# A change to a kernel

A Trainium2 kernel in Tile for eight cores. Each change is traced through the code before it is run; then its result is given, and at the end why.

## The inputs

From the reference program:

~~~python
kernel_name = 'mk_seq_preln_d1_jaxref_r4_7fe4c6'
~~~

The reference program's inputs, by name, type and shape, before any split over the cores:

~~~text
L0_attn_x: bfloat16 [2, 4096, 256]
L0_attn_ln1_g: bfloat16 [256]
L0_attn_ln1_b: bfloat16 [256]
L0_attn_wq: bfloat16 [256, 256]
L0_attn_wk: bfloat16 [256, 256]
L0_attn_wv: bfloat16 [256, 256]
L0_attn_wo: bfloat16 [256, 256]
L0_attn_ln2_g: bfloat16 [256]
L0_attn_ln2_b: bfloat16 [256]
L0_attn_w1: bfloat16 [256, 1024]
L0_attn_w2: bfloat16 [1024, 256]
L0_ffn_CB: bfloat16 [256, 256]
L0_ffn_SCB: bfloat16 [256]
L0_ffn_bias: bfloat16 [256]
~~~

## The kernel

This version passes the check below.

~~~python
import ml_dtypes
import numpy as np
from concourse import bass, mybir
from concourse.libnrt import ArmIdentity
from concourse.replica_groups import get_dma_mask_from_physical
BF = mybir.dt.bfloat16
F32 = mybir.dt.float32
I8 = mybir.dt.int8
AF = mybir.ActivationFunctionType
OP = mybir.AluOpType
ET = mybir.EngineType
EPS = 1e-5
def input_shard_spec():
    return {"L0_attn_x": ("core_a", ("core_b", "hbm"), None)}
def _target(arm, rank):
    base = arm.logical - arm.logical % 8
    for k in range(128):
        a = ArmIdentity(k, n=128)
        if a.logical == base + rank:
            return a.pa
    raise AssertionError
def _consts():
    ident = np.eye(128, dtype=np.float32)
    p = np.arange(128)
    blk = (p[:, None] // 16 == p[None, :] // 16).astype(np.float32)
    return np.concatenate([ident, blk], axis=1).astype(ml_dtypes.bfloat16)
def kernel(tc, ins, outs):
    nc = tc.nc
    x = ins["L0_attn_x"]
    out = outs[0]
    NT = 8
    CHUNKS = [(0, 1), (1, 2), (3, 2), (5, 2), (7, 1)]
    NCH = len(CHUNKS)
    table = nc.inline_tensor(_consts())
    with (
        tc.sbuf_pool(name="const", bufs=1) as cp,
        tc.sbuf_pool(name="act", bufs=1) as ap,
        tc.sbuf_pool(name="work", bufs=3) as wp,
        tc.psum_pool(name="ps", bufs=2) as pp,
    ):
        def mm_tile(shape, name, dt=F32):
            return pp.tile(shape, dt, name=name, tag="mm", bufs=3)
        def tp_tile(name):
            return pp.tile([128, 1024], BF, name=name, tag="tp", bufs=2)
        def ff_tile(shape, name):
            return pp.tile(shape, F32, name=name, tag="ff", bufs=3)
        kvf = [cp.tile([128, 132], F32, name=f"kvx{i}") for i in range(4)]
        kvx = [t[:, 0:128].bitcast(BF) for t in kvf]
        recv = [cp.tile([128, 7, n, 256], BF, name=f"recv{i}") for i, (t0, n) in enumerate(CHUNKS)]
        xt = ap.tile([128, NT, 256], BF, name="xt")
        xv = x[0].rearrange("(p t) d -> p t d", p=128)
        cb = cp.tile([128, 256], BF, name="cbf")
        ident = cb[:, 0:128]
        blkm = cb[:, 128:256]
        vec = cp.tile([4, 128], BF, name="vec")
        vec2 = cp.tile([6, 128], BF, name="vec2")
        brow = cp.tile([128, 256], BF, name="brow")
        ones = cp.tile([128, 512], BF, name="ones")
        mhalf = cp.tile([128, 16], F32, name="mhalf")
        cst = cp.tile([128, 3], F32, name="cst")
        brows = cp.tile([128, 512], BF, name="brows")
        cols = cp.tile([128, 4], F32, name="cols")
        b1b = cp.tile([128, 2], BF, name="b1b")
        g2b = cp.tile([128, 4], F32, name="g2b")
        scbs = cp.tile([128, 2], F32, name="scbs")
        mv = ap.tile([128, NT, 2], F32, name="mv1")
        lg = ap.tile([128, NT], F32, name="lg")
        r01 = ap.tile([128, NT], F32, name="r01")
        tw = ap.tile([128, NT], F32, name="tw")
        rr = ap.tile([128, NT], F32, name="rr")
        shift = ap.tile([128, NT], F32, name="shift")
        n1 = ap.tile([128, NT, 256], BF, name="n1")
        uT = ap.tile([128, 2, 1024], BF, name="uT")
        phk = ap.tile([128, NT, 256], BF, name="phk")
        phq = ap.tile([128, 2, 1024], BF, name="phq")
        phn = ap.tile([128, 2, 1024], BF, name="phn")
        Gs = ap.tile([128, 2, 256], BF, name="Gs")
        bv = cp.tile([128, 2], F32, name="bv")
        Bm = cp.tile([128, 2, 128], BF, name="Bm")
        Qs = cp.tile([128, 2, 256], F32, name="Qs")
        cws = cp.tile([128, 2, 256], BF, name="cws")
        cT = cp.tile([128, 2, 256], BF, name="cT")
        zall = ap.tile([128, 2], F32, name="zall")
        z2 = ap.tile([128, 2], F32, name="z2")
        zblk = ap.tile([128, 2, 128], BF, name="zblk")
        Ps = ap.tile([128, 2, 256], BF, name="Ps")
        def loadw(name, kc, n, eng):
            t = cp.tile([128, kc, n], BF, name="w_" + name)
            eng.dma_start(out=t[:], in_=ins[name][:].rearrange("(c p) n -> p c n", p=128))
            return t
        def loadv(v, i, name):
            nc.gpsimd.dma_start(out=v[2 * i:2 * i + 2, :], in_=ins[name][:].rearrange("(c d) -> c d", c=2))
        def stats1(c):
            stats(xt[:, 2 * c:2 * c + 2, :], mv[:, 2 * c:2 * c + 2, :], 2)
        def lnexp(c):
            s = slice(2 * c, 2 * c + 2)
            nc.scalar.activation(lg[:, s], mv[:, s, 1], AF.Ln, bias=cst[:, 0:1], scale=1.0 + EPS)
            nc.scalar.activation(r01[:, s], lg[:, s], AF.Exp, scale=-0.5)
        def norm1(c):
            for t in (2 * c, 2 * c + 1):
                nc.vector.tensor_scalar(n1[:, t, :], xt[:, t, :], mv[:, t, 0:1], r01[:, t:t + 1], op0=OP.subtract, op1=OP.mult)
        tps = {}
        kps = {}
        eks = {}
        def trans1(c):
            tp = tp_tile("tp")
            tps[c] = tp[:, 0:512].rearrange("p (h n) -> p h n", h=2)
            for i in range(2):
                for h in range(2):
                    nc.tensor.transpose(tps[c][:, h, 128 * i:128 * i + 128], n1[:, 2 * c + i, 128 * h:128 * h + 128], ident)
        def evac1(c):
            nc.scalar.copy(uT[:, :, 256 * c:256 * c + 256], tps[c])
        def kmm(c):
            kp = mm_tile([128, 2, 256], "kp")
            kps[c] = kp
            for i in range(2):
                for h in range(2):
                    nc.tensor.matmul(kp[:, i, :], uT[:, h, 256 * c + 128 * i:256 * c + 128 * i + 128], gwk[:, h, :], start=(h == 0), stop=False)
                nc.tensor.matmul(kp[:, i, :], ones[:, 0:128], brows[:, 0:256], start=False, stop=True)
        def kexp(c):
            eks[c] = wp.tile([128, 2, 256], BF, name="ek")
            nc.scalar.activation(eks[c][:], kps[c][:], AF.Exp, bias=cst[:, 2:3])
        def kphi(c):
            nc.vector.scalar_tensor_tensor(phk[:, 2 * c:2 * c + 2, :], kps[c][:], 1.0, eks[c][:], op0=OP.max, op1=OP.min)
        def gmm(c):
            for t in (2 * c, 2 * c + 1):
                for h in range(2):
                    nc.tensor.matmul(G[h][:], n1[:, t, 128 * h:128 * h + 128], phk[:, t, :], start=(t == 0), stop=(t == NT - 1))
        qps, eqs = {}, {}
        def qmm(n, m):
            qp = mm_tile([128, 512], "qp")
            qps[n, m] = qp
            for h in range(2):
                nc.tensor.matmul(qp[:], gwq[:, h, 128 * m:128 * m + 128], uT[:, h, 512 * n:512 * n + 512], start=(h == 0), stop=False)
            nc.tensor.matmul(qp[:], brows[:, 256 + 128 * m:384 + 128 * m], ones[:, 0:512], start=False, stop=True)
        def qexp(n, m):
            eqs[n, m] = wp.tile([128, 512], BF, name="eq")
            nc.scalar.activation(eqs[n, m][:], qps[n, m][:], AF.Exp, bias=cst[:, 2:3])
        def qphi(n, m):
            nc.vector.scalar_tensor_tensor(phq[:, m, 512 * n:512 * n + 512], qps[n, m][:], 1.0, eqs[n, m][:], op0=OP.max, op1=OP.min)
        dps, rds = {}, {}
        def denmm(n, c):
            dps[n, c] = mm_tile([128, 512], "dp")
            nc.tensor.matmul(dps[n, c][:], zblk[:, c, :], phq[:, c, 512 * n:512 * n + 512], start=True, stop=True)
        def denact(n):
            ld = [wp.tile([128, 512], F32, name=f"ld{c}") for c in range(2)]
            for c in range(2):
                nc.scalar.activation(ld[c][:], dps[n, c][:], AF.Ln, bias=cst[:, 1:2])
            for c in range(2):
                rds[n, c] = wp.tile([128, 512], BF, name=f"rd{c}")
                nc.scalar.activation(rds[n, c][:], ld[c][:], AF.Exp, scale=-1.0)
        def denmul(n, c):
            nc.vector.tensor_tensor(phn[:, c, 512 * n:512 * n + 512], phq[:, c, 512 * n:512 * n + 512], rds[n, c][:], op=OP.mult)
        S = [dict() for _ in range(NCH)]
        def stats(src, dst, n):
            st = [wp.tile([128, 6], F32, name=f"st{i}") for i in range(n)]
            for i in range(n):
                nc.vector.bn_stats(st[i][:], src[:, i, :])
            for i in range(n):
                nc.vector.bn_aggr(dst[:, i, :], st[i][:])
        def rstd(mv_t, n):
            e = wp.tile([128, n], F32, name=f"e{n}")
            r = wp.tile([128, n], F32, name=f"r{n}")
            nc.gpsimd.tensor_scalar(e[:], mv_t[:, :, 1], EPS, None, op0=OP.add)
            nc.gpsimd.tensor_tensor(r[:], e[:], mhalf[:, 0:n], op=OP.pow)
            return r
        def ymm(c):
            t0, n = CHUNKS[c]
            yp = mm_tile([128, n, 256], "yp")
            S[c]["yp"] = yp
            for i in range(n):
                t = t0 + i
                for h in range(2):
                    nc.tensor.matmul(yp[:, i, :], phn[:, h, 128 * t:128 * t + 128], Ps[:, h, :], start=(h == 0), stop=(h == 1))
        def x2(c):
            t0, n = CHUNKS[c]
            yp = S[c]["yp"]
            S[c]["x2"] = x2_ = wp.tile([128, n, 256], BF, name=f"x2_{n}")
            S[c]["m2"] = m2 = wp.tile([128, n, 2], F32, name=f"m2_{n}")
            for i in range(n):
                t = t0 + i
                nc.vector.scalar_tensor_tensor(x2_[:, i, :], xt[:, t, :], rr[:, t:t + 1], yp[:, i, :], op0=OP.mult, op1=OP.add)
            stats(x2_, m2, n)
        def pool2(c):
            t0, n = CHUNKS[c]
            S[c]["r2"] = rstd(S[c]["m2"], n)
            S[c]["sx"] = sx = wp.tile([128, n, 256], BF, name=f"sx_{n}")
            nc.gpsimd.tensor_tensor(sx[:], S[c]["x2"][:], xt[:, t0:t0 + n, :], op=OP.add)
        def norm2(c):
            t0, n = CHUNKS[c]
            S[c]["n2"] = n2 = wp.tile([128, n, 256], BF, name=f"n2_{n}")
            for i in range(n):
                nc.vector.tensor_scalar(n2[:, i, :], S[c]["x2"][:, i, :], S[c]["m2"][:, i, 0:1], S[c]["r2"][:, i:i + 1], op0=OP.subtract, op1=OP.mult)
        def transn(c, key):
            t0, n = CHUNKS[c]
            tp = tp_tile("tpn")
            v = tp[:, 0:256 * n].rearrange("p (h n) -> p h n", h=2)
            S[c]["tp" + key] = v
            for i in range(n):
                for h in range(2):
                    nc.tensor.transpose(v[:, h, 128 * i:128 * i + 128], S[c][key][:, i, 128 * h:128 * h + 128], ident)
        def evach(c):
            t0, n = CHUNKS[c]
            S[c]["hT"] = hT = wp.tile([128, 2, 128 * n], BF, name=f"hT_{n}")
            for h in range(2):
                nc.scalar.activation(hT[:, h, :], S[c]["tpn2"][:, h, :], AF.Identity, bias=g2b[:, 2 + h:3 + h], scale=g2b[:, h:h + 1])
        def groups(c):
            return 2 * CHUNKS[c][1]
        def ff1(c, g):
            t0, n = CHUNKS[c]
            per = 4 // n
            hT = S[c]["hT"]
            fp = ff_tile([128, per, 128 * n], "fp")
            S[c]["fp", g] = fp
            for j in range(per):
                f = g * per + j
                for h in range(2):
                    nc.tensor.matmul(fp[:, j, :], w1[:, h, 128 * f:128 * f + 128], hT[:, h, :], start=(h == 0), stop=(h == 1))
        def quant(c, g):
            t0, n = CHUNKS[c]
            per = 4 // n
            if g % 2 == 0:
                S[c]["qi"] = wp.tile([128, 2 * per, 128 * n], I8, name=f"qi_{n}")
            u = g % 2
            nc.vector.tensor_scalar(S[c]["qi"][:, u * per:u * per + per, :], S[c]["fp", g][:], 127.0, -128.0, op0=OP.min, op1=OP.max)
        def gelu(c, g2):
            t0, n = CHUNKS[c]
            per = 4 // n
            if g2 == 0:
                S[c]["ge"] = wp.tile([128, 8, 128 * n], BF, name=f"ge_{n}", bufs=2)
            nc.scalar.activation(S[c]["ge"][:, 2 * g2 * per:2 * (g2 + 1) * per, :], S[c]["qi"][:], AF.Gelu_apprx_tanh, scale=0.1)
        def ff2(c):
            t0, n = CHUNKS[c]
            S[c]["x4p"] = x4p = mm_tile([128, n, 256], "x4p")
            ge = S[c]["ge"]
            for i in range(n):
                nc.tensor.matmul(x4p[:, i, :], ident, S[c]["sx"][:, i, :], start=True, stop=False)
                for f in range(8):
                    nc.tensor.matmul(x4p[:, i, :], ge[:, f, 128 * i:128 * i + 128], w2[:, f, :], start=False, stop=(f == 7))
        def evac4(c):
            t0, n = CHUNKS[c]
            S[c]["x4"] = wp.tile([128, n, 256], BF, name=f"x4_{n}")
            nc.scalar.copy(S[c]["x4"][:], S[c]["x4p"][:])
        def stats4(c):
            t0, n = CHUNKS[c]
            S[c]["m3"] = m3 = wp.tile([128, n, 2], F32, name=f"m3_{n}")
            stats(S[c]["x4"], m3, n)
        def pool4(c):
            n = CHUNKS[c][1]
            S[c]["r3"] = rstd(S[c]["m3"], n)
            S[c]["x4b"] = wp.tile([128, n, 256], BF, name=f"x4b_{n}")
            nc.gpsimd.tensor_tensor(S[c]["x4b"][:], S[c]["x4"][:], brow[:].unsqueeze(1).to_broadcast([128, n, 256]), op=OP.add)
        def norm3(c):
            t0, n = CHUNKS[c]
            S[c]["n3"] = n3 = wp.tile([128, n, 256], BF, name=f"n3_{n}")
            for i in range(n):
                nc.vector.tensor_scalar(n3[:, i, :], S[c]["x4"][:, i, :], S[c]["m3"][:, i, 0:1], S[c]["r3"][:, i:i + 1], op0=OP.subtract, op1=OP.mult)
        def evaca(c):
            t0, n = CHUNKS[c]
            S[c]["aT"] = aT = wp.tile([128, 2, 128 * n], BF, name=f"aT_{n}")
            nc.scalar.copy(aT[:], S[c]["tpn3"])
        def cbmm(c):
            t0, n = CHUNKS[c]
            S[c]["op"] = op_ = mm_tile([128, n, 256], "op_")
            for i in range(n):
                nc.tensor.matmul(op_[:, i, :], ident, S[c]["x4b"][:, i, :], start=True, stop=False)
                for h in range(2):
                    nc.tensor.matmul(op_[:, i, :], S[c]["aT"][:, h, 128 * i:128 * i + 128], cT[:, h, :], start=False, stop=(h == 1))
        def evaco(c):
            t0, n = CHUNKS[c]
            S[c]["ot"] = ot = wp.tile([128, n, 256], BF, name=f"ot_{n}")
            for i in range(n):
                nc.scalar.activation(ot[:, i, :], S[c]["op"][:, i, :], AF.Identity, bias=shift[:, t0 + i:t0 + i + 1])
        ov = out[:].rearrange("b s d -> (b s) d").rearrange("(r p t) d -> p r t d", r=8, p=128)
        def send(cc, c):
            t0, n = CHUNKS[c]
            ts = slice(t0, t0 + n)
            ot = S[c]["ot"]
            for arm in tc.SwitchCoreId([ET.Pool, ET.SP], n=128):
                rank = arm.logical % 8
                if rank == 0:
                    nc.sync.dma_start(out=ov[:, 0, ts, :], in_=ot[:])
                    cc.wait_inc(cc.sems[1 + c], 3 * 16 + 4 * 8, acquire=[recv[c][:]])
                    nc.sync.dma_start(out=ov[:, 1:8, ts, :], in_=recv[c][:])
                else:
                    pa = _target(arm, 0)
                    cc.remote_dma(recv[c][:, rank - 1, :, :], ot[:], remote_sem=cc.sems[1 + c], pid=pa.pnc, routing_id=pa.rid,
                                  dma_engine_mask=get_dma_mask_from_physical(arm.pa.phys, pa.phys))
        with tc.manual_schedule():
            for i in range(2):
                nc.sync.dma_start(out=xt[:, 2 * i:2 * i + 2, :], in_=xv[:, 2 * i:2 * i + 2, :])
            nc.scalar.dma_start(out=cb[:], in_=table[:])
            wk = loadw("L0_attn_wk", 2, 256, nc.scalar)
            nc.scalar.preload_act_table_set("natural_log_exp_and_others")
            for i in range(2, 4):
                nc.sync.dma_start(out=xt[:, 2 * i:2 * i + 2, :], in_=xv[:, 2 * i:2 * i + 2, :])
            loadv(vec, 0, "L0_attn_ln1_g")
            loadv(vec, 1, "L0_attn_ln1_b")
            for i, n in enumerate(("L0_attn_ln2_g", "L0_attn_ln2_b", "L0_ffn_SCB")):
                loadv(vec2, i, n)
            nc.gpsimd.dma_start(out=brow[:], in_=ins["L0_ffn_bias"][:].unsqueeze(0).to_broadcast([128, 256]))
            wv = loadw("L0_attn_wv", 2, 256, nc.sync)
            wq = loadw("L0_attn_wq", 2, 256, nc.sync)
            wo = loadw("L0_attn_wo", 2, 256, nc.sync)
            cw = loadw("L0_ffn_CB", 2, 256, nc.sync)
            w1 = loadw("L0_attn_w1", 2, 1024, nc.sync)
            w2 = loadw("L0_attn_w2", 8, 256, nc.sync)
            gwk = cp.tile([128, 2, 256], BF, name="gwk")
            gwv = cp.tile([128, 2, 256], BF, name="gwv")
            gwq = cp.tile([128, 2, 256], BF, name="gwq")
            nc.vector.memset(cst[:, 0:1], EPS * EPS)
            nc.vector.memset(cst[:, 1:2], 1e-6)
            nc.vector.memset(cst[:, 2:3], -1.0)
            nc.vector.memset(ones[:], 1.0)
            nc.vector.memset(mhalf[:], -0.5)
            nc.vector.memset(brows[:], 0.0)
            nc.vector.memset(brows[0:2, :], 1.0)
            wps = mm_tile([128, 512], "wps")
            for _ in range(9):
                nc.tensor.matmul(wps[:], ones[:, 0:128], ones[:], start=True, stop=True)
            stats1(0)
            lnexp(0)
            stats1(1)
            norm1(0)
            trans1(0)
            vps = ff_tile([128, 512], "vps").bitcast(BF)
            nc.tensor.transpose(vps[:, 0:4], vec[:], ident[0:4, 0:4])
            nc.vector.tensor_copy(cols[:], vps[:, 0:4])
            nc.vector.tensor_copy(b1b[:], cols[:, 2:4])
            lnexp(1)
            bkp = mm_tile([1, 256], "bkp")
            for h in range(2):
                nc.tensor.matmul(bkp[:], b1b[:, h:h + 1], wk[:, h, :], start=(h == 0), stop=(h == 1))
            for c in range(2):
                nc.scalar.activation(gwk[:, c, :], wk[:, c, :], AF.Identity, scale=cols[:, c:c + 1])
            evac1(0)
            nc.scalar.copy(brows[0:1, 0:256], bkp[:])
            for c in range(2):
                nc.gpsimd.tensor_scalar(gwv[:, c, :], wv[:, c, :], cols[:, c:c + 1], None, op0=OP.mult)
            for c in range(2):
                nc.gpsimd.tensor_scalar(gwq[:, c, :], wq[:, c, :], cols[:, c:c + 1], None, op0=OP.mult)
            norm1(1)
            stats1(2)
            trans1(1)
            lnexp(2)
            evac1(1)
            kmm(0)
            kexp(0)
            norm1(2)
            stats1(3)
            trans1(2)
            lnexp(3)
            evac1(2)
            kmm(1)
            kexp(1)
            G = [ff_tile([128, 256], "G0"), ff_tile([128, 256], "G1")]
            norm1(3)
            kphi(0)
            trans1(3)
            evac1(3)
            kmm(2)
            kexp(2)
            gmm(0)
            kphi(1)
            kmm(3)
            kexp(3)
            gmm(1)
            kphi(2)
            bqp = ff_tile([128, 512], "bqp")
            for h in range(2):
                nc.tensor.matmul(bqp[0:1, 0:256], b1b[:, h:h + 1], wq[:, h, :], start=(h == 0), stop=(h == 1))
            nc.scalar.copy(brows[0:1, 256:512], bqp[0:1, 0:256])
            gmm(2)
            qmm(0, 0)
            kphi(3)
            qexp(0, 0)
            gmm(3)
            zp = ff_tile([128, 2], "zp")
            for h in range(2):
                for t in range(NT):
                    nc.tensor.matmul(zp[:, h:h + 1], phk[:, t, 128 * h:128 * h + 128], ones[:, 0:1], start=(t == 0), stop=(t == NT - 1))
            nc.vector.tensor_copy(Gs[:, 0, :], G[0][:])
            nc.scalar.copy(Gs[:, 1, :], G[1][:])
            nc.vector.tensor_copy(kvf[0][:, 128:130], zp[:])
            qmm(0, 1)
            kvp = mm_tile([128, 2, 128], "kvp")
            for c in range(2):
                for h in range(2):
                    nc.tensor.matmul(kvp[:, c, :], gwv[:, h, 128 * c:128 * c + 128], Gs[:, h, 128 * c:128 * c + 128], start=(h == 0), stop=(h == 1))
            for c in range(2):
                nc.vector.tensor_tensor(kvx[0][:, 128 * c:128 * c + 128], kvp[:, c, :], blkm, op=OP.mult)
            nc.gpsimd.tensor_scalar(tw[:], mv[:, :, 1], EPS, None, op0=OP.add)
            nc.gpsimd.tensor_tensor(rr[:], tw[:], mhalf[:, 0:NT], op=OP.pow)
        cm = tc.collective(
            replica_groups=[list(range(8))],
            shared_outs=[t[:] for t in kvf[1:]] + [t[:] for t in recv],
            sems=1 + NCH,
        )
        with cm as cc:
            for arm in tc.SwitchCoreId([ET.Pool], n=128):
                rank = arm.logical % 8
                dsts = []
                for d in (1, 2, 3):
                    pa = _target(arm, rank ^ d)
                    dsts.append(bass.Dst(kvf[d][:, 0:130], rid=pa.rid, pnc=pa.pnc, write_sem=cc.sems[0].sem))
                cc.remote_dma_fused([bass.RemoteDMATransfer(dma_engine_mask=0xFFFF, srcs=[kvf[0][:, 0:130]], dsts=dsts)])
            cc.wait_inc(cc.sems[0], 48, acquire=[t[:] for t in kvf[1:]])
            with tc.manual_schedule():
                qphi(0, 0)
                qexp(0, 1)
                qmm(1, 0)
                qexp(1, 0)
                qphi(0, 1)
                bvp = ff_tile([128, 512], "bvp")
                for m in range(2):
                    for h in range(2):
                        nc.tensor.matmul(bvp[:, m:m + 1], wv[:, h, 128 * m:128 * m + 128], b1b[:, h:h + 1], start=(h == 0), stop=(h == 1))
                vps2 = bvp.bitcast(BF)
                nc.tensor.transpose(vps2[:, 128:134], vec2[:], ident[0:6, 0:6])
                qmm(1, 1)
                qexp(1, 1)
                nc.vector.tensor_copy(bv[:], bvp[:, 0:2])
                nc.vector.tensor_scalar(g2b[:], vps2[:, 128:132], 10.0, None, op0=OP.mult)
                nc.vector.tensor_scalar(scbs[:], vps2[:, 132:134], 1.0 / 127.0, None, op0=OP.mult)
                for c in range(2):
                    nc.vector.tensor_scalar(Bm[:, c, :], blkm, bv[:, c:c + 1], None, op0=OP.mult)
                Qp = ff_tile([128, 2, 256], "Qp")
                for c in range(2):
                    nc.tensor.matmul(Qp[:, c, :], Bm[:, c, :], wo[:, c, :], start=True, stop=True)
                nc.scalar.copy(Qs[:], Qp[:])
                qphi(1, 0)
                for c in range(2):
                    nc.gpsimd.tensor_scalar(cws[:, c, :], cw[:, c, :], scbs[:, c:c + 1], None, op0=OP.mult)
                nc.vector.scalar_tensor_tensor(shift[:], mv[:, :, 0], -1.0, rr[:], op0=OP.mult, op1=OP.mult)
                zs = [t[:, 128:130] for t in kvf]
                nc.vector.tensor_tensor(zall[:], zs[0], zs[1], op=OP.add)
                nc.vector.tensor_tensor(z2[:], zs[2], zs[3], op=OP.add)
                nc.vector.tensor_tensor(zall[:], zall[:], z2[:], op=OP.add)
                for c in range(2):
                    nc.vector.tensor_scalar(zblk[:, c, :], blkm, zall[:, c:c + 1], None, op0=OP.mult)
                qphi(1, 1)
                denmm(0, 0)
                denmm(0, 1)
                denact(0)
                Pp = ff_tile([128, 2, 256], "Pp")
                for c in range(2):
                    for r in range(4):
                        nc.tensor.matmul(Pp[:, c, :], kvx[r][:, 128 * c:128 * c + 128], wo[:, c, :], start=(r == 0), stop=(r == 3))
                for c in range(2):
                    nc.vector.scalar_tensor_tensor(Ps[:, c, :], Qs[:, c, :], zall[:, c:c + 1], Pp[:, c, :], op0=OP.mult, op1=OP.add)
                denmul(0, 0)
                denmul(0, 1)
                ymm(0)
                denmm(1, 0)
                denmm(1, 1)
                x2(0)
                pool2(0)
                denact(1)
                denmul(1, 0)
                denmul(1, 1)
                norm2(0)
                transn(0, "n2")
                evach(0)
                cps = tp_tile("cps")[:, 0:512].rearrange("p (h n) -> p h n", h=2)
                for h in range(2):
                    for c in range(2):
                        nc.tensor.transpose(cps[:, h, 128 * c:128 * c + 128], cws[:, c, 128 * h:128 * h + 128], ident)
                nc.scalar.copy(cT[:], cps)
            for c in range(NCH + 2):
                a, b, d = c + 1, c - 1, c - 2
                A, M, B, D = a < NCH, c < NCH, 0 <= b < NCH, 0 <= d < NCH
                with tc.manual_schedule():
                    if A:
                        ymm(a)
                        x2(a)
                        pool2(a)
                    half = groups(c) // 2 if M else 0
                    if M:
                        for g in range(half):
                            ff1(c, g)
                    if D:
                        transn(d, "n3")
                        evaca(d)
                    if M:
                        for g in range(half):
                            quant(c, g)
                            if g % 2:
                                gelu(c, g // 2)
                    if A:
                        norm2(a)
                    if B:
                        ff2(b)
                        evac4(b)
                    if D:
                        cbmm(d)
                    if A:
                        transn(a, "n2")
                    if B:
                        stats4(b)
                        pool4(b)
                    if D:
                        evaco(d)
                    if A:
                        evach(a)
                    if M:
                        for g in range(half, groups(c)):
                            ff1(c, g)
                        for g in range(half, groups(c)):
                            quant(c, g)
                            if g % 2:
                                gelu(c, g // 2)
                    if B:
                        norm3(b)
                if D:
                    send(cc, d)
~~~

## The check

Each version is built for the chip and then run in the instruction-level simulator with its race detector on. The run must end, and the outputs must be finite and agree with the reference within bounds. A version can fail by a data race, a semaphore race, a deadlock, NaN or inf, wrong values, a read of memory that it has not written, or a refusal by the build. The simulator fills memory that was never written with NaN and refuses most reads of bytes that still belong to an earlier tile. Tile gives a tile its slot at its first write; tiles of one tag take their slots in the order in which the code first writes them, while other ready work may be reordered; a deadlock over slots is found when the kernel is built.

## Change 1, to the kernel above

~~~diff
--- before.py
+++ after.py
@@ -44,8 +44,9 @@
             return pp.tile([128, 1024], BF, name=name, tag="tp", bufs=2)
         def ff_tile(shape, name):
             return pp.tile(shape, F32, name=name, tag="ff", bufs=3)
-        kvf = [cp.tile([128, 132], F32, name=f"kvx{i}") for i in range(4)]
-        kvx = [t[:, 0:128].bitcast(BF) for t in kvf]
+        kvmine = cp.tile([128, 132], F32, name="kvmine")
+        kvall = cp.tile([128, 3, 132], F32, name="kvall")
+        kvx = [kvmine[:, 0:128].bitcast(BF)] + [kvall[:, i, 0:128].bitcast(BF) for i in range(3)]
         recv = [cp.tile([128, 7, n, 256], BF, name=f"recv{i}") for i, (t0, n) in enumerate(CHUNKS)]
         xt = ap.tile([128, NT, 256], BF, name="xt")
         xv = x[0].rearrange("(p t) d -> p t d", p=128)
@@ -57,7 +58,7 @@
         brow = cp.tile([128, 256], BF, name="brow")
         ones = cp.tile([128, 512], BF, name="ones")
         mhalf = cp.tile([128, 16], F32, name="mhalf")
-        cst = cp.tile([128, 3], F32, name="cst")
+        cst = cp.tile([128, 4], F32, name="cst")
         brows = cp.tile([128, 512], BF, name="brows")
         cols = cp.tile([128, 4], F32, name="cols")
         b1b = cp.tile([128, 2], BF, name="b1b")
@@ -79,6 +80,7 @@
         Bm = cp.tile([128, 2, 128], BF, name="Bm")
         Qs = cp.tile([128, 2, 256], F32, name="Qs")
         cws = cp.tile([128, 2, 256], BF, name="cws")
+        cm_ = cp.tile([128, 2], F32, name="cm_")
         cT = cp.tile([128, 2, 256], BF, name="cT")
         zall = ap.tile([128, 2], F32, name="zall")
         z2 = ap.tile([128, 2], F32, name="z2")
@@ -139,18 +141,21 @@
         def qphi(n, m):
             nc.vector.scalar_tensor_tensor(phq[:, m, 512 * n:512 * n + 512], qps[n, m][:], 1.0, eqs[n, m][:], op0=OP.max, op1=OP.min)
         dps, rds = {}, {}
-        def denmm(n, c):
-            dps[n, c] = mm_tile([128, 512], "dp")
-            nc.tensor.matmul(dps[n, c][:], zblk[:, c, :], phq[:, c, 512 * n:512 * n + 512], start=True, stop=True)
-        def denact(n):
-            ld = [wp.tile([128, 512], F32, name=f"ld{c}") for c in range(2)]
+        def denmm(k):
+            t0, n = CHUNKS[k]
+            dps[k] = ff_tile([128, 2, 128 * n], "dp")
             for c in range(2):
-                nc.scalar.activation(ld[c][:], dps[n, c][:], AF.Ln, bias=cst[:, 1:2])
-            for c in range(2):
-                rds[n, c] = wp.tile([128, 512], BF, name=f"rd{c}")
-                nc.scalar.activation(rds[n, c][:], ld[c][:], AF.Exp, scale=-1.0)
-        def denmul(n, c):
-            nc.vector.tensor_tensor(phn[:, c, 512 * n:512 * n + 512], phq[:, c, 512 * n:512 * n + 512], rds[n, c][:], op=OP.mult)
+                nc.tensor.matmul(dps[k][:, c, :], zblk[:, c, :], phq[:, c, 128 * t0:128 * (t0 + n)], start=True, stop=True)
+        def denact(k):
+            t0, n = CHUNKS[k]
+            ld = wp.tile([128, 2, 128 * n], F32, name=f"ld{n}")
+            nc.scalar.activation(ld[:], dps[k][:], AF.Ln, bias=cst[:, 1:2])
+            rds[k] = ap.tile([128, 2, 128 * n], BF, name=f"rd{k}")
+            nc.scalar.activation(rds[k][:], ld[:], AF.Exp, scale=-1.0)
+        def denmul(k):
+            t0, n = CHUNKS[k]
+            ts = slice(128 * t0, 128 * (t0 + n))
+            nc.vector.tensor_tensor(phn[:, :, ts], phq[:, :, ts], rds[k][:], op=OP.mult)
         S = [dict() for _ in range(NCH)]
         def stats(src, dst, n):
             st = [wp.tile([128, 6], F32, name=f"st{i}") for i in range(n)]
@@ -181,9 +186,16 @@
                 t = t0 + i
                 nc.vector.scalar_tensor_tensor(x2_[:, i, :], xt[:, t, :], rr[:, t:t + 1], yp[:, i, :], op0=OP.mult, op1=OP.add)
             stats(x2_, m2, n)
+        def rstd_act(c):
+            n = CHUNKS[c][1]
+            e = wp.tile([128, n], F32, name=f"e{n}")
+            S[c]["r2"] = r = wp.tile([128, n], F32, name=f"r{n}")
+            nc.scalar.activation(e[:], S[c]["m2"][:, :, 1], AF.Ln, bias=cst[:, 3:4])
+            nc.scalar.activation(r[:], e[:], AF.Exp, scale=-0.5)
         def pool2(c):
             t0, n = CHUNKS[c]
-            S[c]["r2"] = rstd(S[c]["m2"], n)
+            if "r2" not in S[c]:
+                S[c]["r2"] = rstd(S[c]["m2"], n)
             S[c]["sx"] = sx = wp.tile([128, n, 256], BF, name=f"sx_{n}")
             nc.gpsimd.tensor_tensor(sx[:], S[c]["x2"][:], xt[:, t0:t0 + n, :], op=OP.add)
         def norm2(c):
@@ -248,29 +260,25 @@
         def pool4(c):
             n = CHUNKS[c][1]
             S[c]["r3"] = rstd(S[c]["m3"], n)
-            S[c]["x4b"] = wp.tile([128, n, 256], BF, name=f"x4b_{n}")
-            nc.gpsimd.tensor_tensor(S[c]["x4b"][:], S[c]["x4"][:], brow[:].unsqueeze(1).to_broadcast([128, n, 256]), op=OP.add)
-        def norm3(c):
-            t0, n = CHUNKS[c]
-            S[c]["n3"] = n3 = wp.tile([128, n, 256], BF, name=f"n3_{n}")
-            for i in range(n):
-                nc.vector.tensor_scalar(n3[:, i, :], S[c]["x4"][:, i, :], S[c]["m3"][:, i, 0:1], S[c]["r3"][:, i:i + 1], op0=OP.subtract, op1=OP.mult)
+            t0 = CHUNKS[c][0]
+            S[c]["x4b"] = wp.tile([128, n, 256], F32, name=f"x4b_{n}")
+            for i in range(n):
+                nc.gpsimd.scalar_tensor_tensor(S[c]["x4b"][:, i, :], S[c]["x4"][:, i, :], shift[:, t0 + i:t0 + i + 1], brow[:], op0=OP.add, op1=OP.add)
         def evaca(c):
             t0, n = CHUNKS[c]
             S[c]["aT"] = aT = wp.tile([128, 2, 128 * n], BF, name=f"aT_{n}")
-            nc.scalar.copy(aT[:], S[c]["tpn3"])
+            nc.scalar.copy(aT[:], S[c]["tpx4"])
         def cbmm(c):
             t0, n = CHUNKS[c]
             S[c]["op"] = op_ = mm_tile([128, n, 256], "op_")
             for i in range(n):
-                nc.tensor.matmul(op_[:, i, :], ident, S[c]["x4b"][:, i, :], start=True, stop=False)
-                for h in range(2):
-                    nc.tensor.matmul(op_[:, i, :], S[c]["aT"][:, h, 128 * i:128 * i + 128], cT[:, h, :], start=False, stop=(h == 1))
+                for h in range(2):
+                    nc.tensor.matmul(op_[:, i, :], S[c]["aT"][:, h, 128 * i:128 * i + 128], cT[:, h, :], start=(h == 0), stop=(h == 1))
         def evaco(c):
             t0, n = CHUNKS[c]
             S[c]["ot"] = ot = wp.tile([128, n, 256], BF, name=f"ot_{n}")
             for i in range(n):
-                nc.scalar.activation(ot[:, i, :], S[c]["op"][:, i, :], AF.Identity, bias=shift[:, t0 + i:t0 + i + 1])
+                nc.vector.scalar_tensor_tensor(ot[:, i, :], S[c]["op"][:, i, :], S[c]["r3"][:, i:i + 1], S[c]["x4b"][:, i, :], op0=OP.mult, op1=OP.add)
         ov = out[:].rearrange("b s d -> (b s) d").rearrange("(r p t) d -> p r t d", r=8, p=128)
         def send(cc, c):
             t0, n = CHUNKS[c]
@@ -279,7 +287,6 @@
             for arm in tc.SwitchCoreId([ET.Pool, ET.SP], n=128):
                 rank = arm.logical % 8
                 if rank == 0:
-                    nc.sync.dma_start(out=ov[:, 0, ts, :], in_=ot[:])
                     cc.wait_inc(cc.sems[1 + c], 3 * 16 + 4 * 8, acquire=[recv[c][:]])
                     nc.sync.dma_start(out=ov[:, 1:8, ts, :], in_=recv[c][:])
                 else:
@@ -318,43 +325,44 @@
             wps = mm_tile([128, 512], "wps")
             for _ in range(9):
                 nc.tensor.matmul(wps[:], ones[:, 0:128], ones[:], start=True, stop=True)
+            nc.vector.memset(cst[:, 3:4], EPS)
             stats1(0)
             lnexp(0)
             stats1(1)
+            lnexp(1)
             norm1(0)
             trans1(0)
             vps = ff_tile([128, 512], "vps").bitcast(BF)
             nc.tensor.transpose(vps[:, 0:4], vec[:], ident[0:4, 0:4])
+            stats1(2)
             nc.vector.tensor_copy(cols[:], vps[:, 0:4])
+            evac1(0)
+            lnexp(2)
+            norm1(1)
             nc.vector.tensor_copy(b1b[:], cols[:, 2:4])
-            lnexp(1)
+            for c in range(2):
+                nc.vector.tensor_scalar(gwk[:, c, :], wk[:, c, :], cols[:, c:c + 1], None, op0=OP.mult)
+            trans1(1)
             bkp = mm_tile([1, 256], "bkp")
             for h in range(2):
                 nc.tensor.matmul(bkp[:], b1b[:, h:h + 1], wk[:, h, :], start=(h == 0), stop=(h == 1))
-            for c in range(2):
-                nc.scalar.activation(gwk[:, c, :], wk[:, c, :], AF.Identity, scale=cols[:, c:c + 1])
-            evac1(0)
             nc.scalar.copy(brows[0:1, 0:256], bkp[:])
             for c in range(2):
                 nc.gpsimd.tensor_scalar(gwv[:, c, :], wv[:, c, :], cols[:, c:c + 1], None, op0=OP.mult)
             for c in range(2):
                 nc.gpsimd.tensor_scalar(gwq[:, c, :], wq[:, c, :], cols[:, c:c + 1], None, op0=OP.mult)
-            norm1(1)
-            stats1(2)
-            trans1(1)
-            lnexp(2)
+            stats1(3)
             evac1(1)
             kmm(0)
+            norm1(2)
+            lnexp(3)
             kexp(0)
-            norm1(2)
-            stats1(3)
             trans1(2)
-            lnexp(3)
             evac1(2)
             kmm(1)
+            norm1(3)
             kexp(1)
             G = [ff_tile([128, 256], "G0"), ff_tile([128, 256], "G1")]
-            norm1(3)
             kphi(0)
             trans1(3)
             evac1(3)
@@ -370,9 +378,9 @@
             for h in range(2):
                 nc.tensor.matmul(bqp[0:1, 0:256], b1b[:, h:h + 1], wq[:, h, :], start=(h == 0), stop=(h == 1))
             nc.scalar.copy(brows[0:1, 256:512], bqp[0:1, 0:256])
+            kphi(3)
             gmm(2)
             qmm(0, 0)
-            kphi(3)
             qexp(0, 0)
             gmm(3)
             zp = ff_tile([128, 2], "zp")
@@ -381,7 +389,7 @@
                     nc.tensor.matmul(zp[:, h:h + 1], phk[:, t, 128 * h:128 * h + 128], ones[:, 0:1], start=(t == 0), stop=(t == NT - 1))
             nc.vector.tensor_copy(Gs[:, 0, :], G[0][:])
             nc.scalar.copy(Gs[:, 1, :], G[1][:])
-            nc.vector.tensor_copy(kvf[0][:, 128:130], zp[:])
+            nc.vector.tensor_copy(kvmine[:, 128:130], zp[:])
             qmm(0, 1)
             kvp = mm_tile([128, 2, 128], "kvp")
             for c in range(2):
@@ -393,7 +401,7 @@
             nc.gpsimd.tensor_tensor(rr[:], tw[:], mhalf[:, 0:NT], op=OP.pow)
         cm = tc.collective(
             replica_groups=[list(range(8))],
-            shared_outs=[t[:] for t in kvf[1:]] + [t[:] for t in recv],
+            shared_outs=[kvall[:]] + [t[:] for t in recv],
             sems=1 + NCH,
         )
         with cm as cc:
@@ -402,21 +410,21 @@
                 dsts = []
                 for d in (1, 2, 3):
                     pa = _target(arm, rank ^ d)
-                    dsts.append(bass.Dst(kvf[d][:, 0:130], rid=pa.rid, pnc=pa.pnc, write_sem=cc.sems[0].sem))
-                cc.remote_dma_fused([bass.RemoteDMATransfer(dma_engine_mask=0xFFFF, srcs=[kvf[0][:, 0:130]], dsts=dsts)])
-            cc.wait_inc(cc.sems[0], 48, acquire=[t[:] for t in kvf[1:]])
+                    dsts.append(bass.Dst(kvall[:, d - 1, 0:130], rid=pa.rid, pnc=pa.pnc, write_sem=cc.sems[0].sem))
+                cc.remote_dma_fused([bass.RemoteDMATransfer(dma_engine_mask=0xFFFF, srcs=[kvmine[:, 0:130]], dsts=dsts)])
+            cc.wait_inc(cc.sems[0], 48, acquire=[kvall[:]])
             with tc.manual_schedule():
                 qphi(0, 0)
                 qexp(0, 1)
                 qmm(1, 0)
                 qexp(1, 0)
-                qphi(0, 1)
                 bvp = ff_tile([128, 512], "bvp")
                 for m in range(2):
                     for h in range(2):
                         nc.tensor.matmul(bvp[:, m:m + 1], wv[:, h, 128 * m:128 * m + 128], b1b[:, h:h + 1], start=(h == 0), stop=(h == 1))
                 vps2 = bvp.bitcast(BF)
                 nc.tensor.transpose(vps2[:, 128:134], vec2[:], ident[0:6, 0:6])
+                qphi(0, 1)
                 qmm(1, 1)
                 qexp(1, 1)
                 nc.vector.tensor_copy(bv[:], bvp[:, 0:2])
@@ -428,44 +436,45 @@
                 for c in range(2):
                     nc.tensor.matmul(Qp[:, c, :], Bm[:, c, :], wo[:, c, :], start=True, stop=True)
                 nc.scalar.copy(Qs[:], Qp[:])
-                qphi(1, 0)
-                for c in range(2):
-                    nc.gpsimd.tensor_scalar(cws[:, c, :], cw[:, c, :], scbs[:, c:c + 1], None, op0=OP.mult)
-                nc.vector.scalar_tensor_tensor(shift[:], mv[:, :, 0], -1.0, rr[:], op0=OP.mult, op1=OP.mult)
-                zs = [t[:, 128:130] for t in kvf]
-                nc.vector.tensor_tensor(zall[:], zs[0], zs[1], op=OP.add)
-                nc.vector.tensor_tensor(z2[:], zs[2], zs[3], op=OP.add)
-                nc.vector.tensor_tensor(zall[:], zall[:], z2[:], op=OP.add)
+                cst2 = [cp.tile([128, 6], F32, name=f"cst2_{c}") for c in range(2)]
+                cmv = cp.tile([128, 2, 2], F32, name="cmv")
+                nc.vector.tensor_reduce(z2[:], kvall[:, :, 128:130].rearrange("p r c -> p c r"), op=OP.add, axis=mybir.AxisListType.X)
+                nc.vector.tensor_tensor(zall[:], kvmine[:, 128:130], z2[:], op=OP.add)
                 for c in range(2):
                     nc.vector.tensor_scalar(zblk[:, c, :], blkm, zall[:, c:c + 1], None, op0=OP.mult)
-                qphi(1, 1)
-                denmm(0, 0)
-                denmm(0, 1)
+                denmm(0)
                 denact(0)
                 Pp = ff_tile([128, 2, 256], "Pp")
                 for c in range(2):
                     for r in range(4):
                         nc.tensor.matmul(Pp[:, c, :], kvx[r][:, 128 * c:128 * c + 128], wo[:, c, :], start=(r == 0), stop=(r == 3))
+                qphi(1, 0)
+                denmul(0)
                 for c in range(2):
                     nc.vector.scalar_tensor_tensor(Ps[:, c, :], Qs[:, c, :], zall[:, c:c + 1], Pp[:, c, :], op0=OP.mult, op1=OP.add)
-                denmul(0, 0)
-                denmul(0, 1)
                 ymm(0)
-                denmm(1, 0)
-                denmm(1, 1)
+                qphi(1, 1)
+                for k in range(1, NCH):
+                    denmm(k)
+                denact(1)
                 x2(0)
+                nc.vector.scalar_tensor_tensor(shift[:], mv[:, :, 0], -1.0, rr[:], op0=OP.mult, op1=OP.mult)
+                rstd_act(0)
                 pool2(0)
-                denact(1)
-                denmul(1, 0)
-                denmul(1, 1)
+                denmul(1)
+                denact(2)
                 norm2(0)
                 transn(0, "n2")
                 evach(0)
-                cps = tp_tile("cps")[:, 0:512].rearrange("p (h n) -> p h n", h=2)
-                for h in range(2):
-                    for c in range(2):
-                        nc.tensor.transpose(cps[:, h, 128 * c:128 * c + 128], cws[:, c, 128 * h:128 * h + 128], ident)
-                nc.scalar.copy(cT[:], cps)
+                denact(3)
+                denact(4)
+                nc.scalar.preload_act_table_set("gelu_apprx_tanh_and_others")
+                for c in range(2):
+                    nc.vector.bn_stats(cst2[c][:], cw[:, c, :])
+                for c in range(2):
+                    nc.vector.bn_aggr(cmv[:, c, :], cst2[c][:])
+                for c in range(2):
+                    nc.gpsimd.tensor_scalar(cws[:, c, :], cw[:, c, :], cmv[:, c, 0:1], scbs[:, c:c + 1], op0=OP.subtract, op1=OP.mult)
             for c in range(NCH + 2):
                 a, b, d = c + 1, c - 1, c - 2
                 A, M, B, D = a < NCH, c < NCH, 0 <= b < NCH, 0 <= d < NCH
@@ -474,42 +483,48 @@
                         ymm(a)
                         x2(a)
                         pool2(a)
+                        if a + 1 < NCH:
+                            denmul(a + 1)
                     half = groups(c) // 2 if M else 0
                     if M:
                         for g in range(half):
                             ff1(c, g)
-                    if D:
-                        transn(d, "n3")
-                        evaca(d)
-                    if M:
                         for g in range(half):
                             quant(c, g)
                             if g % 2:
                                 gelu(c, g // 2)
+                    if D:
+                        cbmm(d)
+                        evaco(d)
+                        nc.scalar.dma_start(out=ov[:, 0, CHUNKS[d][0]:CHUNKS[d][0] + CHUNKS[d][1], :], in_=S[d]["ot"][:])
                     if A:
                         norm2(a)
+                    if c == 1:
+                        cps = tp_tile("cps")[:, 0:512].rearrange("p (h n) -> p h n", h=2)
+                        for h in range(2):
+                            for k in range(2):
+                                nc.tensor.transpose(cps[:, h, 128 * k:128 * k + 128], cws[:, k, 128 * h:128 * h + 128], ident)
+                        nc.scalar.copy(cT[:], cps)
                     if B:
                         ff2(b)
                         evac4(b)
-                    if D:
-                        cbmm(d)
                     if A:
                         transn(a, "n2")
                     if B:
                         stats4(b)
                         pool4(b)
-                    if D:
-                        evaco(d)
                     if A:
                         evach(a)
                     if M:
                         for g in range(half, groups(c)):
                             ff1(c, g)
+                    if B:
+                        transn(b, "x4")
+                        evaca(b)
+                    if M:
                         for g in range(half, groups(c)):
                             quant(c, g)
                             if g % 2:
                                 gelu(c, g // 2)
-                    if B:
-                        norm3(b)
                 if D:
                     send(cc, d)
~~~

### Trace

1. The hunks in order:
- `kvf` becomes `kvmine` [128,132] and `kvall` [128,3,132]; `kvx` is rebuilt from them.
- `cst` gains a column; an unused `cm_` is added.
- `denmm/denact/denmul` go per chunk, on tag `ff` instead of `mm`, with `ld1/ld2` in `wp` and `rd0..rd4` in `ap`.
- `rstd_act(c)` is added; `pool2` skips `rstd` if "r2" exists.
- `x4b` becomes F32 with `shift` inside; `norm3` goes; `evaca` reads "tpx4"; `cbmm` loses the identity matmul; `evaco` moves to the Vector engine.
- `send` loses rank 0's local store; a Scalar-queue store replaces it on all ranks.
- The opening block is reordered, and `gwk` moves to Vector.
- `zall` comes from a reduce; `cws` is centred; a table preload is added; `cps` moves to loop trip 1.

2. Exchange buffers. Who writes what `kvx[1..3]` and the z columns read? `bass.Dst(kvall[:, d - 1, 0:130]` for d=1,2,3 fills rows 0,1,2, columns 0..129. `kvx` reads columns 0..127, and the reduce reads `kvall[:, :, 128:130]`. Columns 130 and 131 are unread. The semaphore still gets 3 × 16 = 48, and `acquire=[kvall[:]]` covers all three rows. `kvmine` columns 0..127 come from the `kvx[0]` products and 128..129 from `zp`, both before the transfer. The regrouping holds.

3. The reduce: input viewed "p c r" is [128,2,3], X reduces r, output `z2` is [128,2], all F32 in SBUF, along the free dimension. Adding `kvmine[:, 128:130]` gives the same four-term sum, in another order.

4. Opening order. Each `lnexp(c)` follows `stats1(c)`, each `norm1(c)` follows `lnexp(c)`, and `trans1(c)` follows `norm1(c)`. `gwk` reads `cols`, copied from `vps` earlier, and precedes `kmm(0)`. The `brows` row copy also precedes `kmm(0)`. The `tp` tag has two slots: tp0 is read by `evac1(0)` before tp1 is written in code. `kphi(3)` before `gmm(2)` is harmless, since `kmm(3)` and `kexp(3)` precede. Nothing here reads ahead of its writer.

5. Tag `mm`, 3 slots, around the collective: qp00, qp01, kvp, qp10, qp11, yp0. qp10 takes the slot of qp00 or kvp, whose readers precede it. At qp11, `qphi(0, 1)` still precedes `qmm(1, 1)`. At `ymm(0)` only qp11 is surely live, because `qphi(1, 0)` now stands before it. Closed.

6. Tag `ff`, 3 slots: order bvp, Qp, dp0, Pp, dp1, dp2, dp3, dp4. `for k in range(1, NCH): denmm(k)` writes four tiles before `denact(1)` reads the first. Is that a slot cycle? dp1 takes Qp's slot (freed by the `Qs` copy), dp2 takes dp0's (freed by `denact(0)`), dp3 takes Pp's (freed by the `Ps` operations). dp4 needs dp1's, freed by the Ln of `denact(1)`, later in the text. That Ln is on the Scalar engine; before it there stand `denact(0)` and earlier work, none needing denmm(4). Its input is denmm(1), ahead of denmm(4) on TensorE. So TensorE stands at denmm(4) while the Scalar engine proceeds and frees the slot. No cycle exists if the order is kept per engine; a global text order would jam. The check's text says other ready work may be reordered, so this closes with residual doubt about `manual_schedule`.

7. `denmm(3)` waits for `Ps` on Vector, behind `denmul(0)` and `qphi(1, 0)`, which need only earlier work. `rstd_act(0)` needs `x2(0)`, which needs `ymm(0)`, ahead of denmm(1). `evach(0)` needs `transn(0, "n2")` after denmm(4), and dp4's slot comes from `denact(1)`, ahead of `evach(0)`. The first fp of trip 0 takes a slot freed by `denact(2)`. All resolve.

8. Den tiles: n=2 gives 2×256 F32 = 2048 bytes, one bank. Two `start=True` groups share it, but each is one matmul; by the Trainium skill's PSUM page `first_mm` clears bits and not data, so the c=0 half survives. denmm(2) covers tokens 384..639 and needs both `qphi(1, 0)` and `qphi(1, 1)`, which precede it.

9. `denmul` coverage: 0 and 1 before the loop; trip 0 does `ymm(1)` then `denmul(2)`; trip 1 `ymm(2)`, `denmul(3)`; trip 2 `denmul(4)`; trip 3 `ymm(4)`. Every `phn` chunk is written first.

10. `rstd_act`: Ln(var + `cst[:, 3:4]`), then Exp × -0.5. The column is set by `nc.vector.memset(cst[:, 3:4], EPS)`. Both come before the gelu table preload, as do denact(3) and denact(4). After it the Scalar engine runs gelu, copy and Identity; the skill lists cheap functions in every set. The set name in the preload is not verifiable in full.

11. Third norm algebra. Was n3 @ cT, with n3 = (x4 − mean)·r. Now `cws` = (cw − row mean over the 256 inputs)·scb, transposed to `cT`. Sum of x4·(cw − mean cw) equals sum of (x4 − mean x4)·cw, and `evaco` multiplies by `r3`. `x4b` = x4 + shift + bias in F32. Same value; bf16 rounding differs slightly. `cmv[:, c, 0:1]` is the mean column, and `cw` rows are outputs, so the axis is right.

12. Operands: GpSimd reads only SBUF (`x4`, `shift`, `brow`, `cw`). `evaco` takes one PSUM tensor (`op`) plus SBUF `x4b`, so the one-PSUM-input rule holds. The `cws` pointer scalars are both F32.

13. Loop trips. Trip 1: `cps` writes tp and is copied to `cT`; `cbmm(0)` comes in trip 2. Also trip 1: ff2(0), evac4, stats4, pool4, `transn(0, "x4")`, key "tpx4" as `evaca` reads. Trip 2: `cbmm(0)`, `evaco(0)` read r3, x4b, aT of trip 1. Tag r2, a middle stretch: r(3) in trip 2, r3(1) in trip 2, read in trip 3 while r3(2) is written afterward; three slots suffice. tp at trip 1: cps, tpn2(2), tpx4(0); cps is copied before the third. Trips 5 and 6 run only B/D, then D; trip 6 does chunk 4.

14. Is `shift` ready? It is written before `pool2(0)`; pool4(0) is in trip 1. Closed.

15. Space: `x4b` grows by 4.5 KiB over its three buffers, `n3` removed saves 4.5 KiB; ld falls from 12 to 9 KiB and rd from 6 to 4. Total shrinks, apart from a few small tiles.

16. The store `nc.scalar.dma_start(out=ov[:, 0, ...], in_=S[d]["ot"][:])` now runs on all eight ranks. On rank 0 it is row 0, disjoint from `ov[:, 1:8`. On ranks 1..7 it writes that rank's `out`. If `out` were one buffer for all cores this would race; but `send` ships every other rank's tile to rank 0's SBUF, which points to per-core outputs. The declaration is not printed. `ot` is read by two DMAs, both reads.

17. Weighing: no certain fault. The main doubts are the four `dp` tiles on three slots (a build deadlock only under global order) and the all-rank store to `out` (a race only if shared). The riskiest new access is denmm(4) into dp1's slot, closed by the Ln in `denact(1)`, which nothing on TensorE behind it holds up. The forecast is a pass.

Verdict before the run: it passes the check (chance of passing: 77 in 100).

### Result

The version was refused by the build.

~~~text
ValueError: I-766: Engine Pool is invalid for TensorScalarPtr instruction. Must be DVE. A scalar_tensor_tensor runs only on the Vector engine (DVE), and the compiler refuses the program. Use nc.vector.scalar_tensor_tensor
~~~

## Trying a fix

The message refuses a `TensorScalarPtr` instruction on engine Pool and says that `scalar_tensor_tensor` runs only on the Vector engine. In the printed code one line issues that operation from GpSimd: `nc.gpsimd.scalar_tensor_tensor` in `pool4`. The change wrote it to fold `shift` and `brow` into the F32 `x4b`, where a plain `tensor_tensor` stood before. Step 12 of the trace checked only that GpSimd's operands lie in SBUF, and not whether that engine has the operation. The repair must keep x4 + shift + bias with the same F32 result. The same call on `nc.vector` does so in one instruction, from three SBUF operands on all 128 partitions. The other `scalar_tensor_tensor` calls are already on Vector; the remaining GpSimd compute calls are `tensor_scalar` and `tensor_tensor`, forms that the passing kernel also uses there.

~~~diff
--- before.py
+++ after.py
@@ -264,5 +264,5 @@
             S[c]["x4b"] = wp.tile([128, n, 256], F32, name=f"x4b_{n}")
             for i in range(n):
-                nc.gpsimd.scalar_tensor_tensor(S[c]["x4b"][:, i, :], S[c]["x4"][:, i, :], shift[:, t0 + i:t0 + i + 1], brow[:], op0=OP.add, op1=OP.add)
+                nc.vector.scalar_tensor_tensor(S[c]["x4b"][:, i, :], S[c]["x4"][:, i, :], shift[:, t0 + i:t0 + i + 1], brow[:], op0=OP.add, op1=OP.add)
         def evaca(c):
             t0, n = CHUNKS[c]
~~~

The refused operation now stands on the engine that the message names. On Vector it follows `stats4(b)`, which already waits for the same `x4`, and `shift` is written before the loop, so it adds no waiting cycle and no space. The refusal may have hidden later faults: `dp4` on three `ff` slots before `denact(1)`, the preload's set name, or the store on all ranks. These remain as doubts, but a pass is likelier. Chance of passing: 73 in 100.

The patched version passed the check.

The run confirms the engine as the fault, and the patched version was not run on a chip. The patch cures the fault, gives up Pool's share of the `x4b` sum and adds no ordering beyond the data's and that of the Vector queue. Two statements of the try need correcting. "checked only": step 12 also checked the dtypes of the `cws` scalars. "forms that the passing kernel also uses there": there, `cws` took one pointer scalar and `None`, not two.

## Why change 1 failed

The rule that decides is the message's own: an instruction must be one that its engine has, and a `scalar_tensor_tensor` belongs to the Vector engine. No shape, slot or timing enters, so each call of `pool4` has the fault. Before the change these lines were protected by their form: every `scalar_tensor_tensor` was on `nc.vector`, and Pool's compute instructions were only `tensor_scalar` and `tensor_tensor`.

On a chip. The build refuses this version, so no program exists and nothing reaches a chip.

The trace in hindsight. Step 12 fell short. Its statement on memory is true, "GpSimd reads only SBUF (`x4`, `shift`, `brow`, `cw`)", but it does not ask whether Pool may execute the instruction. Step 1 had reduced the hunk to "`x4b` becomes F32 with `shift` inside", which dropped the engine and the opcode; step 11 then checked only its algebra. The printed code gave the warning: `nc.gpsimd.scalar_tensor_tensor` occurs nowhere in the earlier kernel. That shows a new pairing of engine and instruction, though the ban itself is stated by the message.

Step 15 holds: over three buffers of `x4b_1` and `x4b_2`, F32 in place of BF adds 3 × (512 + 1024) = 4608 bytes, and the removed `n3` tiles give back the same, so that part nets to zero. The rd tiles fall from 6 to 4 KiB as stated.

The four `dp` tiles of step 6 and the store on all ranks of step 16, both named as doubts, stand unchanged in the patched version, which passed. Step 17 was false where it says "no certain fault": the Pool instruction was a certain refusal, and it is not among the doubts listed there. Step 16 ends with "`ot` is read by two DMAs", which holds on ranks 1 to 7 only; on rank 0 the Scalar-queue store is its one reader.

To carry over. When a change moves arithmetic to GpSimd, check the instruction itself against the engine as well as its operands' memory; a `scalar_tensor_tensor` belongs on the Vector engine, and a call form that the earlier kernel never issues on Pool should stay an open question.
